# A change to a kernel

A Trainium2 kernel in raw Bass. Each change is traced through the code before it is run; then its result is given, and at the end why.

## The inputs

From the reference program:

~~~python
kernel_name = 'mk_early_fusion_embed_d1_tok_img768_r4_804004'
~~~

The reference program's inputs, by name, type and shape:

~~~text
x: float32 [64, 3, 64, 64]
x_txt: int32 [64, 77]
mask_BS_i1_0: int32 [64, 77]
pos_BS: int32 [64, 77]
mask_BS_i0_1: int32 [64, 77]
itok_BS_0_3: int32 [64, 77]
itok_BS_0_9: int32 [64, 77]
L0_tok_W: float32 [192, 768]
L0_tok_b: float32 [192]
L0_txt_W_word: float32 [30522, 192]
L0_txt_W_type: float32 [2, 192]
L0_txt_W_pos: float32 [128, 192]
L0_txt_W_match_ent: float32 [2, 192]
L0_txt_W_sf_ent: float32 [4, 192]
L0_txt_W_match_tok: float32 [2, 192]
L0_txt_W_sf_tok: float32 [4, 192]
L0_txt_W_etype: float32 [10, 192]
L0_txt_W_atype_ent: float32 [2, 192]
L0_txt_W_amatch: float32 [4, 192]
L0_txt_ln_gamma: float32 [192]
L0_txt_ln_beta: float32 [192]
L0_attn_w_qkv: float32 [192, 768]
L0_attn_temp: float32 [12, 1]
L0_attn_w_out: float32 [768, 192]
L0_attn_b_out: float32 [192]
L0_ffn_P: float32 [8, 192, 16]
L0_ffn_C: float32 [8, 64, 16]
L0_ffn_W1: float32 [8, 64, 16, 32]
L0_ffn_b1: float32 [8, 64, 32]
L0_ffn_W2: float32 [8, 64, 32, 16]
L0_ffn_b2: float32 [8, 64, 16]
L0_ffn_G1: float32 [128, 64]
L0_ffn_g1b: float32 [64]
L0_ffn_G2: float32 [64, 192]
L0_ffn_g2b: float32 [192]
~~~

## The kernel

This version passes the check below. Parts that the changes do not touch are left out, as marked.

~~~python
from contextlib import ExitStack
import numpy as np
import concourse.bass as bass
from concourse import mybir
from concourse.alu_op_type import AluOpType as ALU
ACT = mybir.ActivationFunctionType
AX = mybir.AxisListType
F32 = mybir.dt.float32
BF16 = mybir.dt.bfloat16
I32 = mybir.dt.int32
B = 64
NI, NT = 16, 77
N = NI + NT
TOK = B * N
D = 192
D1 = D - 128
KIN = 768
KC = KIN // 128
JJ = 11
TT = 112
SMALL = 26
HEADS, DH = 12, 64
INNER = HEADS * DH
CH = INNER // 128
UB = 4
UT = UB * N
ST = 124
SUB = UT // ST
UNITS = B // UB
S, R, M, H, G = 8, 16, 64, 32, 64
E = S * M
# ... lines 32 to 34 left out
EB, KH = M // 16, H // 8
PAIRS = S // 2
BLOCKS = 2 * EB
QUADS = BLOCKS * PAIRS
ZP = [0, 0, 0, 1, 1, 2]
# ... lines 40 to 46 stand in the diff
def wait(eng, sem, value):
    if isinstance(value, int) and value <= 0:
        return
    eng.wait_ge(sem, value)
def build(nc, t):
    with ExitStack() as ctx:
        def sem(name):
            return ctx.enter_context(nc.semaphore(name))
# ... lines 55 to 58 left out
        zq = nc.dram_tensor("z_parts", (3, S * R, TOK), BF16, kind="Internal").ap()
        bq = nc.dram_tensor("bias_codes", (S * R, TOK), F32, kind="Internal").ap()
        gq = nc.dram_tensor("gate_parts", (3, E, TOK), BF16, kind="Internal").ap()
        ident = sb("ident", [128, 128])
        w1s = sb("w1_stack", [ZROWS, E * H], BF16)
        w2p = sb("w2_pad", [128, S * 16, 32])
        b2p = sb("b2_pad", [128, PAIRS, 3, 32], BF16)
        sel = sb("sel", [128, 128], BF16)
        g1w = sb("g1w", [128, G])
        g1b = sb("g1b", [G, 1])
# ... lines 69 to 82 stand in the diff
                    names = "abcd"[:len(shape)]
                    ap = ap.rearrange(f"p ({' '.join(names)}) -> p {' '.join(names)}",
                                      **{n: k for n, k in zip(names, shape)})
                return ap
        banks = [ctx.enter_context(nc.psum_tensor(f"bank{i}", [128, 512], F32)) for i in range(2)]
# ... lines 88 to 95 stand in the diff
        wpos = c1(128, [D])
        wsmall = c1(SMALL, [D])
        rowidx = c1(SMALL, [1])
        iota_i = c1(128, [1], I32)
        iota_f = c1(128, [1])
        widx = c1(TT, [JJ * 4], I32)
        wnow = c1(TT, [2, 4], I32)
        pos_ids = c1(128, [B * NT], I32)
        small_ids = c1(SMALL, [B * NT], I32)
        word = c1(TT, [2, 4, D])
        ohp = c1(128, [2, 4, TT])
        ohs = c1(SMALL, [2, 4, TT])
        emb = c1(TT, [2, 4 * D])
        tst = c1(TT, [4, 6])
# ... lines 110 to 115 stand in the diff
        tbet = c1(TT, [D])
# ... lines 117 to 140 stand in the diff
        xb = c2(ST, [SUB, D])
        st = {k: c2(ST, [SUB, 6]) for k in "AG"}
# ... lines 143 to 146 left out
        xt0 = {k: c2(128, [UT]) for k in "AG"}
        xt1 = {k: c2(D1, [UT]) for k in "AG"}
        wv = c2(128, [CH, UT])
        wsq = c2(128, [CH, UT])
        wpi = c2(128, [CH, UT])
# ... lines 152 to 171 left out
        zr = c2(128, [UT])
        zh = c2(128, [3, UT], BF16)
        sc = c2(ST, [SUB, S, M + 8])
        v8 = c2(ST, [SUB, S, 8])
        v4 = c2(ST, [SUB, S, 8])
        mr = c2(ST, [SUB, S, M + 8])
        sd = c2(ST, [SUB, E])
        se = c2(ST, [SUB, E])
        gu = c2(ST, [SUB, E])
        gs = c2(ST, [SUB, S])
# ... lines 182 to 189 stand in the diff
        hid = c3(128, [4, KH, TN])
        gated = c3(128, [2, PAIRS, KH, TN])
# ... lines 192 to 196 left out
        outt = c3(ST, [2, TSUB, D])
        s_w = sem("weights_loaded")
# ... lines 199 to 208 stand in the diff
        s_tmul, s_to = sem("text_scaled"), sem("text_ready")
        s_todma = [sem("text_stored0"), sem("text_stored1")]
        s_ips, s_iev = sem("image_summed"), sem("image_copied")
        s_idma = [sem("image_stored0"), sem("image_stored1")]
        s_w2l = sem("attention_weights_loaded")
        s_c2 = sem("attention_constants")
        s_c2d = sem("attention_constants_dve")
# ... lines 216 to 250 left out
        def wait_apart(eng, *waits):
            held = [(sm, v if isinstance(v, int) else eng.to_reg(v)) for sm, v in waits]
            if any(not isinstance(v, int) for _, v in held):
                eng.wait_ge(s_const, 1)
            for sm, v in held:
                wait(eng, sm, v)
# ... lines 257 to 261 left out
        h0_b = h0.rearrange("(b n) d -> b n d", b=B)
        h0_u = h0.rearrange("(u s p) d -> u p s d", s=SUB, p=ST)
        h1_u = h1d.rearrange("(u s p) d -> u p s d", s=SUB, p=ST)
        h1_t = h1d.rearrange("(u s p) d -> u p s d", s=TSUB, p=ST)
        out_t = t["out"].rearrange("b n d -> (b n) d").rearrange("(u s p) d -> u p s d", s=TSUB, p=ST)
# ... lines 267 to 288 stand in the diff
            wait(eng, s_bd, 16 * UNITS)
# ... lines 290 to 342 stand in the diff
            def load_xr(u):
                wait_apart(sp, (s_xb, u))
# ... lines 345 to 348 left out
            def store_codes(u):
                wait_apart(sp, (s_z3, u + 1))
                for p in range(3):
                    sp.dma_start(zq[p, :, bass.ds(u * UT, UT)], zh[:, p]).then_inc(s_zd, 16)
            def store_gates(u):
                wait_apart(sp, (s_g3, SUB * (u + 1)))
                for p in range(3):
                    sp.dma_start(gq_w[p, :, :, bass.ds(u * UT, UT)], gh[:, p]).then_inc(s_gd, 16)
            def store_bias(u):
                wait_apart(sp, (s_bt, u + 1))
                sp.dma_start(bq[:, bass.ds(u * UT, UT)], bt).then_inc(s_bd, 16)
            def pass_sp(i):
# ... lines 361 to 368 left out
                if has(i - 3):
                    store_bias(i - 3)
# ... lines 371 to 376 stand in the diff
                pass_sp(i)
            for i in range(UNITS - 1, UNITS + 3):
                pass_sp(i)
            stage2_over(sp)
            def load_codes(tile, half):
                for i in range(6):
                    sp.dma_start(zst[R * i:R * i + R, half],
# ... lines 384 to 398 left out
            def store_out(tile, par):
                wait_apart(sp, (s_out, TSUB // 2 * (tile + 1)))
                sp.dma_start(out_t[tile], outt[:, par]).then_inc(s_od[par], 16)
# ... lines 402 to 408 left out
            for par in range(2):
                sp.sem_inc(s_od[par], 16)
# ... lines 411 to 432 left out
            for par in range(2):
                wait_apart(sp, (s_od[par], 16 * (TILES // 2 + 1)))
# ... lines 435 to 458 stand in the diff
                wait_apart(pool, (s_wnow, jj + 1))
                for bb in range(4):
# ... lines 461 to 544 stand in the diff
                p_.tensor_scalar_add(ve[k], mv[k][:, :, 1], eps).then_inc(s_ve[k], 1)
                pool.wait_ge(s_ve[k], u + 1)
                p_.tensor_tensor(rs[k], ve[k], mh2, ALU.pow).then_inc(s_rs[k], 1)
            def z_rest(u):
                pool.wait_ge(s_z1, u + 1)
                p_.tensor_tensor(zr, zf, zh[:, 0], ALU.subtract).then_inc(s_zr, 1)
            def z_part3(u):
                pool.wait_ge(s_z2, u + 1)
                p_.tensor_tensor(zh[:, 2], zr, zh[:, 1], ALU.subtract).then_inc(s_z3, 1)
            def shift(u, s):
                pool.wait_ge(s_v8, SUB * u + s + 1)
                wait(pool, s_se, SUB * u)
                p_.tensor_tensor(sd[:, s].rearrange("p (a b) -> p a b", a=S), sc[:, s, :, 0:M],
                                 v8[:, s, :, 0:1].to_broadcast([ST, S, M]), ALU.subtract).then_inc(s_sd, 1)
            def gates(u, s):
                pool.wait_ge(s_gr, SUB * u + s + 1)
                wait(pool, s_gt, SUB * u)
                p_.tensor_tensor(gg[:, s].rearrange("p (a b) -> p a b", a=S),
                                 gu[:, s].rearrange("p (a b) -> p a b", a=S),
                                 gr[:, s].unsqueeze(2).to_broadcast([ST, S, M]), ALU.mult).then_inc(s_gg, 1)
            def gate_part3(u, s):
                pool.wait_ge(s_g2, SUB * u + s + 1)
                p_.tensor_tensor(gh[:, 2, :, ST * s:ST * s + ST], grr[:, s],
                                 gh[:, 1, :, ST * s:ST * s + ST], ALU.subtract).then_inc(s_g3, 1)
            def w2_pi(u, c):
                pool.wait_ge(s_wpi, CH * u + c + 1)
                p_.tensor_tensor(w2pi[:, c], wpi[:, c], wv[:, c], ALU.mult).then_inc(s_w2pi, 1)
            def attended(u, c):
# ... lines 573 to 576 left out
                p_.tensor_tensor(o, o, natt[:, c].unsqueeze(2).to_broadcast([128, UB, N]), ALU.mult).then_inc(s_o, 1)
            def residual_biased(u):
                pool.wait_ge(s_xr, 16 * (u + 1))
                wait(pool, s_h1, u)
                p_.tensor_tensor(xb, xr, bout.unsqueeze(1).to_broadcast([ST, SUB, D]), ALU.add).then_inc(s_xb, 1)
# ... lines 582 to 617 left out
            pool.wait_ge(s_w2l, 16 * (6 + UB + S))
# ... lines 619 to 630 left out
            with pool.Fori(0, TILES) as tile:
                wait_apart(pool, (s_comb, tile + 1), (s_bl, 16 * (tile + 1)))
                p_.tensor_tensor(code, comb, bias_t, ALU.add).then_inc(s_cb, 1)
# ... lines 634 to 645 stand in the diff
                a_.copy(xt0[k], banks[0][:, 0:UT])
                a_.copy(xt1[k], banks[1][0:D1, 0:UT]).then_inc(s_xt_[k], 1)
            def w_copy(u, c):
                act.wait_ge(s_wp, CH * u + c + 1)
                wait(act, s_w2pi, CH * (u - 1) + c + 1)
                src = pair0[:, c % 2, 0:UT]
                a_.copy(wv[:, c], src).then_inc(s_wv, 1)
                for b in range(UB):
                    last = a_.activation(wsq[:, c, N * b:N * b + N], src[:, N * b:N * b + N], ACT.Square,
                                         accum_out=n2[:, c, b:b + 1])
                last.then_inc(s_wsq, 1)
            def copy_bias(u):
                act.wait_ge(s_bp, u + 1)
                wait(act, s_bd, 16 * u)
                a_.copy(bt, pair1[:, 0, 0:UT]).then_inc(s_bt, 1)
            def z_copies(u):
# ... lines 662 to 664 left out
                a_.copy(zf, pair1[:, 1, 0:UT]).then_inc(s_zf, 1)
                a_.copy(zh[:, 0], pair1[:, 1, 0:UT]).then_inc(s_z1, 1)
            def z_part2(u):
                act.wait_ge(s_zr, u + 1)
                a_.copy(zh[:, 1], zr).then_inc(s_z2, 1)
            def scores_copy(u, s):
# ... lines 671 to 673 left out
                a_.copy(sc[:, s, :, 0:M], banks[2][0:ST, :].rearrange("p (a b) -> p a b", a=S)).then_inc(s_sc, 1)
            def logits_exp(u):
                act.wait_ge(s_lm, u + 1)
                a_.activation(pe_, lg, ACT.Exp, bias=nmax, accum_out=psm).then_inc(s_pe, 1)
            def scores_exp(u, s):
                act.wait_ge(s_sd, SUB * u + s + 1)
                wait(act, s_gu, SUB * u)
                a_.activation(se[:, s], sd[:, s], ACT.Exp).then_inc(s_se, 1)
# ... lines 682 to 688 left out
            def gate_part2(u, s):
                act.wait_ge(s_grr, SUB * u + s + 1)
                a_.copy(gh[:, 1, :, ST * s:ST * s + ST], grr[:, s]).then_inc(s_g2, 1)
            def pass_act(i):
# ... lines 693 to 719 left out
                if has(g):
                    gate_part2(g, 0)
                    gate_part1(g, 1)
# ... lines 723 to 728 stand in the diff
            for i in range(UNITS, UNITS + 2):
                pass_act(i)
# ... lines 731 to 742 left out
            def copy_code(tile):
                act.wait_ge(s_code, QUADS * (tile + 1))
                a_.copy(comb, code_bank[:, 0:TN]).then_inc(s_comb, 1)
            def gelu_out(tile):
                act.wait_ge(s_f1, tile + 1)
                a_.activation(y1[0:G], out_bank[0:G, 0:TN], ACT.Gelu_apprx_tanh,
                              bias=g1b[:]).then_inc(s_y1, 1)
# ... lines 750 to 758 left out
            with act.Fori(1, TILES) as tile:
                tile_act(tile, False)
            copy_code(TILES - 1)
            gelu_out(TILES - 1)
# ... lines 763 to 768 stand in the diff
            v_.tensor_scalar(small_ids[0:2], small_ids[0:2], 0, None, ALU.is_gt).then_inc(s_cstd, 1)
            dve.wait_ge(s_cstd, 2)
            def onehots(jj, par):
                wait(dve, s_tps, jj - 1)
                v_.tensor_scalar(ohp[:, par].rearrange("p a b -> p (a b)"), pos_ids[:, bass.ds(jj * 448, 448)],
# ... lines 774 to 827 stand in the diff
                    last = v_.bn_stats(st[k][:, s], src[:, s])
                last.then_inc(s_st[k], 1)
            def bn_aggr(k, u):
                wait_apart(dve, (s_st[k], u + 1))
                for s in range(SUB):
                    last = v_.bn_aggr(mv[k][:, s], st[k][:, s])
                last.then_inc(s_mv[k], 1)
            def norm(k, u, src, s):
# ... lines 836 to 842 left out
            def top8(u, s):
                n = SUB * u + s
                wait_apart(dve, (s_sc, n + 1), (s_sd, SUB * u))
                for g in range(S):
                    last = v_.max(v8[:, s, g], sc[:, s, g, 0:M])
                last.then_inc(s_v8, 1)
# ... lines 849 to 851 left out
            def mark(u, s):
                wait_apart(dve, (s_v4, SUB * u + s + 1))
                for g in range(S):
                    last = v_.match_replace(mr[:, s, g], v4[:, s, g], sc[:, s, g], CHOSEN)
                last.then_inc(s_mr, 1)
            def raw(u, s):
# ... lines 858 to 861 left out
                v_.scalar_tensor_tensor(out=gu[:, s].rearrange("p (a b) -> p a b", a=S), in0=mr[:, s, :, 0:M],
                                        scalar=CHOSEN, in1=se[:, s].rearrange("p (a b) -> p a b", a=S),
                                        op0=ALU.is_equal, op1=ALU.mult).then_inc(s_gu, 1)
# ... lines 865 to 916 left out
            def head_weights(u):
                dve.wait_ge(s_inv, u + 1)
                for b in range(UB):
                    last = v_.tensor_tensor(lsel[:, b, :, 0:HEADS], maskh,
# ... lines 921 to 1028 left out
            def gate_quad(tile, quad):
# ... lines 1030 to 1032 left out
                if j == 0:
                    wait(dve, s_code, QUADS * tile + PAIRS * (block - 1))
                v_.tensor_tensor(gated[:, block % 2, j], hid[:, quad % 4],
                                 gate_banks[quad % 2][:, 0:TN].unsqueeze(1).to_broadcast([128, KH, TN]),
                                 ALU.mult).then_inc(s_gat, 1)
            def add_out(tile, half, par):
                dve.wait_ge(s_f2, 2 * tile + half + 1)
                if half == 0:
                    dve.wait_ge(s_h1l, 16 * (tile + 1))
                    if isinstance(tile, int):
                        dve.wait_ge(s_od[par], 16 * (tile // 2 + 1))
                    else:
                        wait(dve, s_od[par], 8 * (tile - par) + 16)
                v_.tensor_tensor(outt[:, par, 2 * half:2 * half + 2],
                                 out_bank[0:ST, 0:2 * D].rearrange("p (a b) -> p a b", a=2),
                                 h1t[:, 2 * half:2 * half + 2], ALU.add).then_inc(s_out, 1)
            def tile_dve(tile, par, first):
                for quad in range(QUADS):
                    gate_quad(tile, quad)
                    if not first:
                        for half in range(2):
                            if quad == OUT2_AT[half] + 1:
                                add_out(tile - 1, half, 1 - par)
            tile_dve(0, 0, True)
            with dve.Fori(0, (TILES - 2) // 2) as i:
                for k in range(2):
                    tile_dve(2 * i + 1 + k, 1 - k, False)
            tile_dve(TILES - 1, 1, False)
            add_out(TILES - 1, 0, 1)
            add_out(TILES - 1, 1, 1)
# ... lines 1063 to 1077 stand in the diff
                for bb in range(4):
                    o = (pair0, pair1)[par][0:TT, bb // 2, D * (bb % 2):D * (bb % 2) + D]
# ... lines 1080 to 1092 stand in the diff
                pe.wait_ge(s_xn[k], u + 1)
                wait(pe, *other_done)
                for s in range(SUB):
                    t_.transpose(banks[0][:, ST * s:ST * s + ST], xn[k][:, s, 0:128], ident[0:ST, 0:ST])
                    last = t_.transpose(banks[1][0:D1, ST * s:ST * s + ST], xn[k][:, s, 128:D],
                                        ident[0:ST, 0:ST])
                last.then_inc(s_tp[k], 1)
            def w_product(u, c):
# ... lines 1101 to 1108 left out
                t_.matmul(o, wq1[:, 128 * c:128 * c + 128], xt1["A"], start=False, stop=True).then_inc(s_wp, 1)
            def bias(u):
# ... lines 1111 to 1117 left out
            def z_product(u):
# ... lines 1119 to 1121 left out
                t_.matmul(pair1[:, 1, 0:UT], pz1, xt1["G"], start=False, stop=True).then_inc(s_z, 1)
            def scores(u, s):
# ... lines 1124 to 1127 left out
                t_.matmul(banks[2][0:ST, :], zf[:, ST * s:ST * s + ST], cbd, start=True, stop=True).then_inc(s_sp, 1)
            def logits(u):
                pe.wait_ge(s_L, u + 1)
                wait(pe, s_bt, u - 2)
                for b in range(UB):
                    for c in range(CH):
                        last = t_.matmul(pair1[32 * b:32 * b + 32, 0, 0:N], lsel[:, b, c],
                                         wsq[:, c, N * b:N * b + N], start=(c == 0), stop=(c == CH - 1))
                last.then_inc(s_lg, 1)
            def spread_pi(u, c):
# ... lines 1138 to 1142 left out
                for b in range(UB):
                    last = t_.matmul(pair0[:, c % 2, (N + 1) * b:(N + 1) * (b + 1)], headsel[:, b, c],
                                     pi, start=True, stop=True)
                last.then_inc(s_pb, 1)
            def gates_transposed(u, s):
                pe.wait_ge(s_z1, u + 1)
                pe.wait_ge(s_gg, SUB * u + s + 1)
                for q in range(4):
                    last = t_.transpose(gt_bank(s)[:, ST * q:ST * q + ST], gg[:, s, 128 * q:128 * q + 128],
                                        ident[0:ST, 0:ST])
                last.then_inc(s_gt, 1)
            def out_product(u, s):
# ... lines 1155 to 1160 left out
                for c in range(CH):
                    last = t_.matmul(o, wpi[:, c, ST * s:ST * s + ST], wout[:, c], start=(c == 0), stop=(c == CH - 1))
# ... lines 1163 to 1224 left out
            def spread(tile, quad):
# ... lines 1226 to 1229 left out
                rows = slice(64 * (j % 2), 64 * (j % 2) + 48)
# ... lines 1231 to 1292 left out
def kernel(**inputs):
# ... lines 1294 to 1300 left out
    tables = [("L0_txt_W_type", m10), ("L0_txt_W_match_tok", m10), ("L0_txt_W_match_ent", m01),
              ("L0_txt_W_sf_tok", i3), ("L0_txt_W_sf_ent", i3), ("L0_txt_W_etype", i9),
              ("L0_txt_W_atype_ent", m10)]
    rows = [a[n].shape[0] for n, _ in tables]
# ... lines 1305 to 1342 left out
~~~

## The check

Each version is built for the chip and then run in the instruction-level simulator with its race detector on. The run must end, and the outputs must be finite and agree with the reference within bounds. A version can fail by a data race, a semaphore race, a deadlock, NaN or inf, wrong values, a read of memory that it has not written, or a refusal by the build. The simulator fills memory that was never written with NaN and refuses most reads of bytes that still belong to an earlier tile. The race detector takes semaphore waits and drains, with what follows from them, as order. Queue order serves between TensorE's matmuls and transposes, except in the row-tile case below; on another engine it does not order a compute instruction's write after an earlier compute instruction's read, whatever the distance. It also counts as data races, when nothing orders them, two engines on one PSUM bank and 32-partition quadrant, reads included; two matmuls from different row tiles of one tiling mode into one bank and quadrant; and two Pool instructions in which different Q7 cores both read or both write the same 16 partitions, the cores being counted from each operand's start partition. A wait on an engine's compute instruction covers its earlier compute instructions. Most reads of SBUF or PSUM bytes last written under another tensor's name are refused, padding included.

## Change 1, to the kernel above

~~~diff
--- before.py
+++ after.py
@@ -40,7 +40,8 @@
 WP = [0, 1, 2, 0, 1, 0]
 ZROWS = 6 * R + 3
 SENTINEL = -3.0e38
-ARENA = 38000
+LATE = 28200
+ARENA = 38300
 CHOSEN = 3.0e38
 EPS_TXT, EPS_LN = 1e-12, 1e-5
 OUT1_AT, OUT2_AT = 8, (11, 13)
@@ -69,14 +70,14 @@
         g2w = sb("g2w", [G + 1, D])
         arena = sb("arena", [128, ARENA])
         class Carver:
-            def __init__(self):
-                self.at = 0
+            def __init__(self, start=0, end=ARENA):
+                self.at, self.end = start, end
             def __call__(self, rows, shape, dt=F32):
                 words = int(np.prod(shape)) * (2 if dt == BF16 else 4)
                 words = -(-words // 4)
                 ap = arena[0:rows, self.at:self.at + words]
                 self.at += words
-                assert self.at <= ARENA, self.at
+                assert self.at <= self.end, self.at
                 if dt != F32:
                     ap = ap.bitcast(dt)
                 if len(shape) > 1:
@@ -88,8 +89,12 @@
         pair0 = ctx.enter_context(nc.psum_tensor("pair0", [128, 2, 512], F32))
         pair1 = ctx.enter_context(nc.psum_tensor("pair1", [128, 2, 512], F32))
         banks += [ctx.enter_context(nc.psum_tensor(f"bank{i}", [128, 512], F32)) for i in range(6, 8)]
-        c1 = Carver()
+        c1 = Carver(0, LATE)
         xt = c1(128, [KC, B * NI])
+        cr = Carver(c1.at - KC * B * NI, c1.at)
+        w1f = cr(128, [2048])
+        w1r = cr(128, [2048])
+        w2f = cr(128, [2048])
         wtok = c1(128, [KC, D])
         tokb = c1(1, [D])
         ones_row = c1(1, [128])
@@ -110,6 +115,7 @@
         tmv = c1(TT, [4, 2])
         tve = c1(TT, [4])
         trs = c1(TT, [4])
+        tneg = c1(TT, [4])
         mhalf = c1(TT, [4])
         tnorm = c1(TT, [2, 4, D])
         tgam = c1(TT, [D])
@@ -117,24 +123,22 @@
         tmul = c1(TT, [4, D])
         tout = c1(TT, [2, 4, D])
         img = c1(128, [2, D])
-        w1f = c1(128, [2048])
-        w1r = c1(128, [2048])
-        w1h = c1(128, [3, 2048], BF16)
         b1f = c1(128, [128])
         b1r = c1(128, [128])
-        b1h = c1(128, [3, 128], BF16)
-        w2f = w1r
         b2f = c1(128, [PAIRS, R])
         b2r = c1(128, [PAIRS, R])
-        c2 = Carver()
-        wq0, wq1 = c2(128, [INNER]), c2(D1, [INNER])
-        wout = c2(128, [CH, D])
-        bout = c2(ST, [D])
-        tempc = c2(128, [1])
-        maskh = c2(128, [CH, HEADS])
-        headsel = c2(128, [UB, CH, 128])
-        pz0, pz1 = c2(128, [128]), c2(D1, [128])
-        cbd = c2(128, [E])
+        cl = Carver(LATE)
+        w1h = cl(128, [3, 2048], BF16)
+        b1h = cl(128, [3, 128], BF16)
+        wq0, wq1 = cl(128, [INNER]), cl(D1, [INNER])
+        wout = cl(128, [CH, D])
+        bout = cl(ST, [D])
+        tempc = cl(128, [1])
+        maskh = cl(128, [CH, HEADS])
+        headsel = cl(128, [UB, CH, 128])
+        pz0, pz1 = cl(128, [128]), cl(D1, [128])
+        cbd = cl(128, [E])
+        c2 = Carver(0, LATE)
         mh2 = c2(ST, [SUB])
         x0 = c2(ST, [SUB, D])
         xr = c2(ST, [SUB, D])
@@ -182,8 +186,9 @@
         gr = c2(ST, [SUB, S])
         gg = c2(ST, [SUB, E])
         grr = c2(128, [SUB, 4, ST])
-        gh = c2(128, [3, 4, UT], BF16)
-        bt = c2(128, [UT])
+        ct = Carver(LATE, LATE + 3 * 1024 + 3 * 64)
+        gh = ct(128, [3, 4, UT], BF16)
+        bt = ct(128, [UT])
         c3 = Carver()
         gst = c3(128, [8, 2, TN], BF16)
         zst = c3(ZROWS, [2, PAIRS, TN], BF16)
@@ -199,10 +204,15 @@
         s_w1f, s_w2f, s_b2f = sem("w1_raw_loaded"), sem("w2_raw_loaded"), sem("b2_raw_loaded")
         s_const = sem("pool_constants")
         s_cstd = sem("dve_constants")
-        s_split = sem("weight_split_steps")
+        s_zero = sem("constants_zeroed")
+        s_wc, s_ws = sem("w1_cast_to_part"), sem("w1_rest_taken")
+        s_bc, s_br = sem("b2_cast_to_part"), sem("b2_rest_taken")
+        s_w2c = sem("w2_placed")
         s_stack = sem("w1_stack_written")
         s_xt = sem("patches_loaded")
         s_tl = sem("text_tables_loaded")
+        s_ix = sem("word_ids_loaded")
+        s_tneg, s_xm = sem("means_negated"), sem("mean_taken_off")
         s_word = [sem("words_gathered0"), sem("words_gathered1")]
         s_oh, s_tps, s_emb, s_tst = sem("onehots_made"), sem("table_rows_summed"), sem("emb_summed"), sem("text_stats")
         s_tmv, s_tve, s_trs, s_tn = sem("text_moments"), sem("text_var_eps"), sem("text_rstd"), sem("text_normed")
@@ -267,22 +277,22 @@
         gq_w = gq.rearrange("p (q e) t -> p e q t", e=128)
         gq_r = gq.rearrange("p (j a o f b m) t -> p a o f b m j t", j=2, a=2, o=2, f=2, b=2)
         zq_r = zq.rearrange("p (j o r) t -> p o r j t", j=PAIRS, o=2)
-        s_b2s = sem("b2_rest")
         s_wnow = sem("word_indices_placed")
         s_bp, s_bt, s_bd, s_bl = (sem("bias_product"), sem("bias_copied"), sem("bias_stored"),
                                   sem("bias_loaded"))
         s_cb = sem("bias_added")
         def stage1_over(eng):
-            wait(eng, s_todma[0], 64 * 6)
-            wait(eng, s_todma[1], 64 * 5)
-            wait(eng, s_idma[0], 16 * 4)
-            wait(eng, s_idma[1], 16 * 4)
-            wait(eng, s_stack, 16 * 9)
-            wait(eng, s_split, 5)
-            wait(eng, s_b2s, 10)
+            eng.wait_ge(s_todma[0], 64 * 6)
+            eng.wait_ge(s_todma[1], 64 * 5)
+            eng.wait_ge(s_idma[0], 16 * 4)
+            eng.wait_ge(s_idma[1], 16 * 4)
+            eng.wait_ge(s_ws, 2)
+            eng.wait_ge(s_bc, 3)
+            eng.wait_ge(s_w2c, 1)
         def has(u):
             return not isinstance(u, int) or 0 <= u < UNITS
         def stage2_over(eng):
+            eng.wait_ge(s_stack, 16 * 9)
             wait(eng, s_h1d, 16 * UNITS)
             wait(eng, s_zd, 48 * UNITS)
             wait(eng, s_gd, 48 * UNITS)
@@ -290,53 +300,46 @@
         block = ctx.enter_context(nc.Block())
         @block.sync
         def _(sp):
-            sp.dma_start(wtok, t["tok_w"].rearrange("(c p) e -> p c e", p=128)).then_inc(s_xt, 16)
-            sp.dma_start(xt, t["x"].rearrange("(c p) n -> p c n", p=128)).then_inc(s_xt, 16)
-            sp.dma_start(tokb, t["tok_b"]).then_inc(s_xt, 16)
+            sp.dma_start(widx, t["word_ids"]).then_inc(s_ix, 16)
+            sp.dma_start(rowidx, t["row_index"]).then_inc(s_tl, 16)
+            sp.dma_start(small_ids, t["small_ids"]).then_inc(s_tl, 16)
             sp.dma_start(pos_ids, t["pos_ids"][0:1, :].to_broadcast([128, B * NT])).then_inc(s_tl, 16)
-            sp.dma_start(small_ids, t["small_ids"]).then_inc(s_tl, 16)
-            sp.dma_start(rowidx, t["row_index"]).then_inc(s_tl, 16)
             sp.dma_start(wpos, t["w_pos"]).then_inc(s_tl, 16)
             sp.dma_start(wsmall, t["w_small"]).then_inc(s_tl, 16)
             sp.dma_start(tgam, t["gamma"][0:1, :].to_broadcast([TT, D])).then_inc(s_tl, 16)
             sp.dma_start(tbet, t["beta"][0:1, :].to_broadcast([TT, D])).then_inc(s_tl, 16)
-            sp.dma_start(w1f, t["w1"]).then_inc(s_w1f, 16)
+            sp.dma_start(wtok, t["tok_w"].rearrange("(c p) e -> p c e", p=128)).then_inc(s_xt, 16)
+            sp.dma_start(tokb, t["tok_b"]).then_inc(s_xt, 16)
+            sp.dma_start(xt, t["x"].rearrange("(c p) n -> p c n", p=128)).then_inc(s_xt, 16)
             sp.dma_start(b1f, t["b1"]).then_inc(s_w1f, 16)
             sp.dma_start(b2f, t["b2"]).then_inc(s_b2f, 16)
             sp.dma_start(g1w[:], t["g1"]).then_inc(s_w, 16)
             sp.dma_start(g1b[:], t["g1b"]).then_inc(s_w, 16)
             sp.dma_start(g2w[0:G], t["g2"]).then_inc(s_w, 16)
             sp.dma_start(g2w[G:G + 1], t["g2b"]).then_inc(s_w, 16)
+            sp.dma_start(wq0, t["w_qkv"][0:128]).then_inc(s_w2l, 16)
+            sp.dma_start(wq1, t["w_qkv"][128:D]).then_inc(s_w2l, 16)
+            sp.dma_start(wout, t["w_out"].rearrange("(c p) e -> p c e", p=128)).then_inc(s_w2l, 16)
+            sp.dma_start(bout, t["b_out"][0:1, :].to_broadcast([ST, D])).then_inc(s_w2l, 16)
+            sp.dma_start(pz0, t["pz"][0:128]).then_inc(s_w2l, 16)
+            sp.dma_start(pz1, t["pz"][128:D]).then_inc(s_w2l, 16)
+            sp.wait_ge(s_zero, 1)
+            for b in range(UB):
+                sp.dma_start(tempc[32 * b:32 * b + HEADS], t["temp"]).then_inc(s_w2l, 16)
+            for s in range(S):
+                sp.dma_start(cbd[R * s:R * s + R, M * s:M * s + M], t["ct"][R * s:R * s + R]).then_inc(s_w2l, 16)
             def store_text(jj, par):
                 wait_apart(sp, (s_to, jj + 1))
                 for bb in range(4):
                     dst = h0_b[16 * bb:16 * bb + 16, bass.ds(NI + 7 * jj, 7), :]
                     sp.dma_start(dst, tout[:, par, bb]).then_inc(s_todma[par], 16)
             store_text(0, 0)
-            wait_apart(sp, (s_split, 4))
-            for i in range(6):
-                sp.dma_start(w1s[R * i:R * i + R].rearrange("r (s x) -> r s x", s=S),
-                             w1h[:, WP[i]]).then_inc(s_stack, 16)
-            for p in range(3):
-                sp.dma_start(w1s[6 * R + p:6 * R + p + 1], b1h[:, p]).then_inc(s_stack, 16)
-            sp.dma_start(w2f, t["w2"]).then_inc(s_w2f, 16)
             store_text(1, 1)
             store_text(2, 0)
             with sp.Fori(0, 4) as pr:
                 store_text(2 * pr + 3, 1)
                 store_text(2 * pr + 4, 0)
             stage1_over(sp)
-            sp.dma_start(wq0, t["w_qkv"][0:128]).then_inc(s_w2l, 16)
-            sp.dma_start(wq1, t["w_qkv"][128:D]).then_inc(s_w2l, 16)
-            sp.dma_start(wout, t["w_out"].rearrange("(c p) e -> p c e", p=128)).then_inc(s_w2l, 16)
-            sp.dma_start(bout, t["b_out"][0:1, :].to_broadcast([ST, D])).then_inc(s_w2l, 16)
-            sp.dma_start(pz0, t["pz"][0:128]).then_inc(s_w2l, 16)
-            sp.dma_start(pz1, t["pz"][128:D]).then_inc(s_w2l, 16)
-            wait_apart(sp, (s_c2d, 1))
-            for b in range(UB):
-                sp.dma_start(tempc[32 * b:32 * b + HEADS], t["temp"]).then_inc(s_w2l, 16)
-            for s in range(S):
-                sp.dma_start(cbd[R * s:R * s + R, M * s:M * s + M], t["ct"][R * s:R * s + R]).then_inc(s_w2l, 16)
             def load_x0(u):
                 wait_apart(sp, (s_xn["A"], u))
                 sp.dma_start(x0, h0_u[u]).then_inc(s_x0, 16)
@@ -371,6 +374,11 @@
                 if has(i - 1):
                     store_h1(i - 1)
             load_x0(0)
+            for i in range(6):
+                sp.dma_start(w1s[R * i:R * i + R].rearrange("r (s x) -> r s x", s=S),
+                             w1h[:, WP[i]]).then_inc(s_stack, 16)
+            for p in range(3):
+                sp.dma_start(w1s[6 * R + p:6 * R + p + 1], b1h[:, p]).then_inc(s_stack, 16)
             for i in range(4):
                 pass_sp(i)
             with sp.Fori(4, UNITS - 1) as i:
@@ -435,24 +443,9 @@
         @block.gpsimd
         def _(pool):
             p_ = nc.gpsimd
-            pool.dma_start(widx, t["word_ids"]).then_inc(s_word[0], 16)
             p_.iota(iota_i, pattern=[[0, 1]], base=0, channel_multiplier=1).then_inc(s_const, 1)
-            p_.memset(ident[:], 0.0).then_inc(s_const, 1)
-            p_.memset(sel[:], 0.0).then_inc(s_const, 1)
             p_.memset(ones_row, 1.0)
             p_.memset(mhalf, -0.5).then_inc(s_const, 1)
-            pool.wait_ge(s_const, 4)
-            p_.affine_select(out=ident[:], in_=ident[:], compare_op=ALU.not_equal, fill=1.0, base=0,
-                             pattern=[[-1, 128]], channel_multiplier=1).then_inc(s_const, 1)
-            for i in range(6):
-                a, p = divmod(i, 3)
-                pool.wait_ge(s_const, 5 + i)
-                v = sel[64 * a:64 * a + 48].rearrange("p (e h) -> p e h", e=16)
-                p_.affine_select(out=v, in_=v, compare_op=ALU.not_equal, fill=1.0, base=-16 * p,
-                                 pattern=[[-1, 16], [0, 8]], channel_multiplier=1).then_inc(s_const, 1)
-            pool.wait_ge(s_const, 11)
-            p_.memset(w2p[:], 0.0)
-            p_.memset(b2p[:], 0.0).then_inc(s_const, 1)
             def gather(jj, par):
                 wait_apart(pool, (s_emb, jj - 1))
                 p_.tensor_copy(wnow[:, par], widx[:, bass.ds(4 * jj, 4)]).then_inc(s_wnow, 1)
@@ -461,84 +454,52 @@
                     p_.indirect_dma_start(
                         word[:, par, bb], None, t["w_word"],
                         bass.IndirectOffsetOnAxis(ap=wnow[:, par, bb:bb + 1], axis=0)).then_inc(s_word[par], 16)
-            def text_rows(jj, par):
+            def text_rstd(jj):
                 wait_apart(pool, (s_tmv, jj + 1))
                 p_.tensor_scalar_add(tve, tmv[:, :, 1], EPS_TXT).then_inc(s_tve, 1)
                 pool.wait_ge(s_tve, jj + 1)
                 p_.tensor_tensor(trs, tve, mhalf, ALU.pow).then_inc(s_trs, 1)
-                pool.wait_ge(s_tn, jj + 1)
-                p_.tensor_tensor(tmul, tnorm[:, par], tgam.unsqueeze(1).to_broadcast([TT, 4, D]),
-                                 ALU.mult).then_inc(s_tmul, 1)
-                pool.wait_ge(s_tmul, jj + 1)
-                wait(pool, s_todma[par], use_count(jj, par))
-                p_.tensor_tensor(tout[:, par], tmul, tbet.unsqueeze(1).to_broadcast([TT, 4, D]),
-                                 ALU.add).then_inc(s_to, 1)
-            def use_count(jj, par):
-                if isinstance(jj, int):
-                    return 64 * (jj // 2)
-                return 32 * (jj - par)
-            pool.wait_ge(s_word[0], 16)
+            pool.wait_ge(s_ix, 16)
             gather(0, 0)
             gather(1, 1)
-            pool.wait_ge(s_tl, 16 * 7)
-            text_rows(0, 0)
-            pool.wait_ge(s_cstd, 3)
-            p_.tensor_tensor(w1r, w1f, w1h[:, 0], ALU.subtract)
-            p_.tensor_tensor(b1r, b1f, b1h[:, 0], ALU.subtract).then_inc(s_split, 1)
-            pool.wait_ge(s_split, 1)
-            p_.tensor_copy(w1h[:, 1], w1r)
-            p_.tensor_copy(b1h[:, 1], b1r).then_inc(s_split, 1)
-            pool.wait_ge(s_split, 2)
-            p_.tensor_tensor(w1h[:, 2], w1r, w1h[:, 1], ALU.subtract)
-            p_.tensor_tensor(b1h[:, 2], b1r, b1h[:, 1], ALU.subtract).then_inc(s_split, 2)
+            pool.wait_ge(s_zero, 1)
+            p_.affine_select(out=ident[:], in_=ident[:], compare_op=ALU.not_equal, fill=1.0, base=0,
+                             pattern=[[-1, 128]], channel_multiplier=1).then_inc(s_const, 1)
+            for i in range(6):
+                a, p = divmod(i, 3)
+                pool.wait_ge(s_const, 3 + i)
+                v = sel[64 * a:64 * a + 48].rearrange("p (e h) -> p e h", e=16)
+                p_.affine_select(out=v, in_=v, compare_op=ALU.not_equal, fill=1.0, base=-16 * p,
+                                 pattern=[[-1, 16], [0, 8]], channel_multiplier=1).then_inc(s_const, 1)
+            pool.wait_ge(s_const, 9)
+            text_rstd(0)
             gather(2, 0)
-            for jj in (1, 2):
-                text_rows(jj, jj % 2)
-                gather(jj + 2, jj % 2)
+            for o in range(2):
+                if o:
+                    pool.wait_ge(s_c2, o)
+                v = maskh[64 * o:64 * o + 64]
+                p_.affine_select(out=v, in_=v, compare_op=ALU.not_equal, fill=1.0, base=-o,
+                                 pattern=[[-2, CH], [1, HEADS]], channel_multiplier=0).then_inc(s_c2, 1)
+            text_rstd(1)
+            gather(3, 1)
+            for b in range(UB):
+                pool.wait_ge(s_c2, 2 + b)
+                v = headsel[32 * b:32 * b + 32, b].rearrange("p c (o d) -> p c o d", o=2)
+                p_.affine_select(out=v, in_=v, compare_op=ALU.not_equal, fill=1.0, base=0,
+                                 pattern=[[-2, CH], [-1, 2], [0, DH]], channel_multiplier=1).then_inc(s_c2, 1)
+            pool.wait_ge(s_c2, 6)
+            text_rstd(2)
+            gather(4, 0)
             with pool.Fori(0, 3) as pr:
                 for k in range(2):
                     jj = 2 * pr + 3 + k
-                    text_rows(jj, 1 - k)
+                    text_rstd(jj)
                     gather(jj + 2, 1 - k)
-            text_rows(9, 1)
-            text_rows(10, 0)
-            pool.wait_ge(s_w2f, 16)
-            w2v = w2f.rearrange("p (j o g r) -> p j o g r", j=PAIRS, o=2, g=16)
-            w2o = w2p[:].rearrange("p (j o g) c -> p j o g c", j=PAIRS, o=2)
-            pool.wait_ge(s_const, 12)
-            for o in range(2):
-                last = p_.tensor_copy(w2o[:, :, o, :, 16 * o:16 * o + 16], w2v[:, :, o])
-            last.then_inc(s_split, 1)
-            pool.wait_ge(s_b2f, 16)
-            src = b2f
-            done = 0
-            for part in range(3):
-                for o in range(2):
-                    rows = slice(64 * o, 64 * o + 64)
-                    p_.tensor_copy(b2p[rows, :, part, 16 * o:16 * o + 16], src[rows]).then_inc(s_b2s, 1)
-                    done += 1
-                    pool.wait_ge(s_b2s, done)
-                    if part < 2:
-                        p_.tensor_tensor(b2r[rows], src[rows], b2p[rows, :, part, 16 * o:16 * o + 16],
-                                         ALU.subtract).then_inc(s_b2s, 1)
-                        done += 1
-                        pool.wait_ge(s_b2s, done)
-                src = b2r
+            text_rstd(9)
+            text_rstd(10)
             stage1_over(pool)
-            p_.memset(maskh, 0.0)
-            p_.memset(headsel, 0.0)
             p_.memset(lsel, 0.0)
             p_.memset(mh2, -0.5).then_inc(s_c2, 1)
-            for o in range(2):
-                pool.wait_ge(s_c2, 1 + o)
-                v = maskh[64 * o:64 * o + 64]
-                p_.affine_select(out=v, in_=v, compare_op=ALU.not_equal, fill=1.0, base=-o,
-                                 pattern=[[-2, CH], [1, HEADS]], channel_multiplier=0).then_inc(s_c2, 1)
-            for b in range(UB):
-                pool.wait_ge(s_c2, 3 + b)
-                v = headsel[32 * b:32 * b + 32, b].rearrange("p c (o d) -> p c o d", o=2)
-                p_.affine_select(out=v, in_=v, compare_op=ALU.not_equal, fill=1.0, base=0,
-                                 pattern=[[-2, CH], [-1, 2], [0, DH]], channel_multiplier=1).then_inc(s_c2, 1)
             pool.wait_ge(s_c2, 7)
             def rstd(k, u, eps):
                 wait_apart(pool, (s_mv[k], u + 1), (s_xn[k], u))
@@ -634,12 +595,54 @@
         @block.scalar
         def _(act):
             a_ = nc.scalar
-            for k in range(8):
+            def image(k):
                 act.wait_ge(s_ips, k + 1)
                 wait(act, s_idma[k % 2], 16 * (k // 2))
                 a_.copy(img[:, k % 2], banks[k % 2][:, 0:D]).then_inc(s_iev, 1)
                 act.wait_ge(s_iev, k + 1)
                 act.dma_start(h0_b[8 * k:8 * k + 8, 0:NI, :], img[:, k % 2]).then_inc(s_idma[k % 2], 16)
+            def mean_off(jj):
+                act.wait_ge(s_tneg, jj + 1)
+                wait(act, s_tmul, jj - 1)
+                for bb in range(4):
+                    last = a_.activation(tnorm[:, jj % 2, bb], emb[:, jj % 2, D * bb:D * bb + D], ACT.Identity,
+                                         bias=tneg[:, bb:bb + 1])
+                last.then_inc(s_xm, 1)
+            def b2_part(part, src):
+                wait(act, s_br, part)
+                for o in range(2):
+                    rows = slice(64 * o, 64 * o + 64)
+                    last = a_.copy(b2p[rows, :, part, 16 * o:16 * o + 16], src[rows])
+                last.then_inc(s_bc, 1)
+            for jj in range(JJ):
+                mean_off(jj)
+                if jj < 4:
+                    image(2 * jj)
+                    image(2 * jj + 1)
+                if jj == 3:
+                    act.wait_ge(s_ips, 8)
+                    act.dma_start(w1f, t["w1"]).then_inc(s_w1f, 16)
+                    act.dma_start(w2f, t["w2"]).then_inc(s_w2f, 16)
+                if jj == 7:
+                    act.wait_ge(s_w1f, 32)
+                    a_.copy(w1h[:, 0], w1f)
+                    a_.copy(b1h[:, 0], b1f).then_inc(s_wc, 1)
+                    act.wait_ge(s_b2f, 16)
+                    act.wait_ge(s_zero, 1)
+                    b2_part(0, b2f)
+                if jj == 8:
+                    act.wait_ge(s_w2f, 16)
+                    w2v = w2f.rearrange("p (j o g r) -> p j o g r", j=PAIRS, o=2, g=16)
+                    w2o = w2p[:].rearrange("p (j o g) c -> p j o g c", j=PAIRS, o=2)
+                    for o in range(2):
+                        last = a_.copy(w2o[:, :, o, :, 16 * o:16 * o + 16], w2v[:, :, o])
+                    last.then_inc(s_w2c, 1)
+                if jj == 9:
+                    act.wait_ge(s_ws, 1)
+                    a_.copy(w1h[:, 1], w1r)
+                    a_.copy(b1h[:, 1], b1r).then_inc(s_wc, 1)
+                    b2_part(1, b2r)
+            b2_part(2, b2r)
             stage1_over(act)
             def xT(k, u):
                 act.wait_ge(s_tp[k], u + 1)
@@ -723,6 +726,8 @@
                     gate_part2(g, 1)
                     gate_part1(g, 2)
             for i in range(4):
+                if i == 2:
+                    act.wait_ge(s_stack, 16 * 9)
                 pass_act(i)
             with act.Fori(4, UNITS) as i:
                 pass_act(i)
@@ -763,6 +768,14 @@
         @block.vector
         def _(dve):
             v_ = nc.vector
+            v_.memset(ident[:], 0.0)
+            v_.memset(sel[:], 0.0)
+            v_.memset(tempc, 0.0)
+            v_.memset(cbd, 0.0)
+            v_.memset(maskh, 0.0)
+            v_.memset(headsel, 0.0)
+            v_.memset(b2p[:], 0.0)
+            v_.memset(w2p[:], 0.0).then_inc(s_zero, 1)
             dve.wait_ge(s_const, 1)
             v_.tensor_copy(iota_f, iota_i).then_inc(s_cstd, 1)
             dve.wait_ge(s_tl, 16 * 7)
@@ -774,54 +787,79 @@
                                  iota_f, None, ALU.is_equal)
                 v_.tensor_scalar(ohs[:, par].rearrange("p a b -> p (a b)"), small_ids[:, bass.ds(jj * 448, 448)],
                                  rowidx, None, ALU.is_equal).then_inc(s_oh, 1)
-            def words(jj, par, base=0):
+            def scaled(jj, par):
+                dve.wait_ge(s_xm, jj + 1)
+                dve.wait_ge(s_trs, jj + 1)
+                for bb in range(4):
+                    last = v_.scalar_tensor_tensor(out=tmul[:, bb], in0=tnorm[:, par, bb], scalar=trs[:, bb:bb + 1],
+                                                   in1=tgam, op0=ALU.mult, op1=ALU.mult)
+                last.then_inc(s_tmul, 1)
+            def shifted(jj, par):
+                dve.wait_ge(s_tmul, jj + 1)
+                wait(dve, s_todma[par], use_count(jj, par))
+                v_.tensor_tensor(tout[:, par], tmul, tbet.unsqueeze(1).to_broadcast([TT, 4, D]),
+                                 ALU.add).then_inc(s_to, 1)
+            def use_count(jj, par):
+                if isinstance(jj, int):
+                    return 64 * (jj // 2)
+                return 32 * (jj - par)
+            def text_step(jj, par):
+                old = not isinstance(jj, int) or jj > 0
+                if not isinstance(jj, int) or jj + 1 < JJ:
+                    onehots(jj + 1, 1 - par)
                 dve.wait_ge(s_tps, jj + 1)
                 if isinstance(jj, int):
-                    uses = jj // 2 + 1
-                    wait(dve, s_word[par], 64 * uses + (16 if par == 0 else 0))
+                    dve.wait_ge(s_word[par], 64 * (jj // 2 + 1))
                 else:
-                    wait(dve, s_word[par], 32 * (jj - par) + 64 + (16 if par == 0 else 0))
+                    dve.wait_ge(s_word[par], 32 * (jj - par) + 64)
                 v_.tensor_tensor(emb[:, par].rearrange("p (a b) -> p a b", a=2),
                                  (pair0, pair1)[par][0:TT, :, 0:2 * D],
                                  word[:, par].rearrange("p (a b) d -> p a (b d)", a=2), ALU.add).then_inc(s_emb, 1)
+                if old:
+                    scaled(jj - 1, 1 - par)
                 dve.wait_ge(s_emb, jj + 1)
                 for bb in range(4):
                     last = v_.bn_stats(tst[:, bb], emb[:, par, D * bb:D * bb + D])
                 last.then_inc(s_tst, 1)
+                if old:
+                    shifted(jj - 1, 1 - par)
                 wait_apart(dve, (s_tst, jj + 1))
                 for bb in range(4):
                     last = v_.bn_aggr(tmv[:, bb], tst[:, bb])
                 last.then_inc(s_tmv, 1)
-            def normed(jj, par):
-                dve.wait_ge(s_trs, jj + 1)
-                wait(dve, s_tmul, jj - 1)
-                for bb in range(4):
-                    last = v_.tensor_scalar(tnorm[:, par, bb], emb[:, par, D * bb:D * bb + D], tmv[:, bb, 0:1],
-                                            trs[:, bb:bb + 1], ALU.subtract, ALU.mult)
-                last.then_inc(s_tn, 1)
+                dve.wait_ge(s_tmv, jj + 1)
+                v_.tensor_scalar(tneg, tmv[:, :, 0], -1.0, None, ALU.mult).then_inc(s_tneg, 1)
             onehots(0, 0)
-            words(0, 0)
-            normed(0, 0)
-            dve.wait_ge(s_w1f, 32)
-            v_.tensor_copy(w1h[:, 0], w1f)
-            v_.tensor_copy(b1h[:, 0], b1f).then_inc(s_cstd, 1)
-            for jj in (1, 2):
-                onehots(jj, jj % 2)
-                words(jj, jj % 2)
-                normed(jj, jj % 2)
-            with dve.Fori(0, 4) as pr:
+            for jj in range(3):
+                text_step(jj, jj % 2)
+            with dve.Fori(0, 3) as pr:
                 for k in range(2):
-                    jj = 2 * pr + 3 + k
-                    onehots(jj, 1 - k)
-                    words(jj, 1 - k)
-                    normed(jj, 1 - k)
+                    text_step(2 * pr + 3 + k, 1 - k)
+            def b2_rest(part, src):
+                dve.wait_ge(s_bc, part + 1)
+                for o in range(2):
+                    rows = slice(64 * o, 64 * o + 64)
+                    last = v_.tensor_tensor(b2r[rows], src[rows], b2p[rows, :, part, 16 * o:16 * o + 16],
+                                            ALU.subtract)
+                last.then_inc(s_br, 1)
+            dve.wait_ge(s_wc, 1)
+            v_.tensor_tensor(b1r, b1f, b1h[:, 0], ALU.subtract)
+            v_.tensor_tensor(w1r, w1f, w1h[:, 0], ALU.subtract).then_inc(s_ws, 1)
+            b2_rest(0, b2f)
+            text_step(9, 1)
+            text_step(10, 0)
+            scaled(10, 0)
+            shifted(10, 0)
+            dve.wait_ge(s_wc, 2)
+            v_.tensor_tensor(b1h[:, 2], b1r, b1h[:, 1], ALU.subtract)
+            v_.tensor_tensor(w1h[:, 2], w1r, w1h[:, 1], ALU.subtract).then_inc(s_ws, 1)
+            dve.wait_ge(s_br, 1)
+            b2_rest(1, b2r)
             stage1_over(dve)
-            v_.memset(tempc, 0.0)
-            v_.memset(cbd, 0.0).then_inc(s_c2d, 1)
             v_.memset(sc[:, :, :, M:M + 8], SENTINEL)
             v_.memset(v4, SENTINEL).then_inc(s_c2d, 1)
             dve.wait_ge(s_c2, 7)
-            dve.wait_ge(s_c2d, 2)
+            dve.wait_ge(s_c2d, 1)
             dve.wait_ge(s_w2l, 16 * (6 + UB + S))
             def bn_stats(k, u, src):
                 for s in range(SUB):
@@ -1063,15 +1101,12 @@
         @block.tensor
         def _(pe):
             t_ = nc.tensor
-            pe.wait_ge(s_xt, 48)
-            pe.wait_ge(s_const, 5)
-            for k in range(8):
+            def image(k):
                 wait(pe, s_iev, k - 1)
                 for c in range(KC):
                     t_.matmul(banks[k % 2][:, 0:D], xt[:, c, 128 * k:128 * k + 128], wtok[:, c],
                               start=(c == 0), stop=False)
                 t_.matmul(banks[k % 2][:, 0:D], ones_row, tokb, start=False, stop=True).then_inc(s_ips, 1)
-            pe.wait_ge(s_tl, 16 * 7)
             def tables(jj, par):
                 pe.wait_ge(s_oh, jj + 1)
                 wait(pe, s_emb, jj - 1)
@@ -1080,13 +1115,21 @@
                     t_.matmul(o, ohp[:, par, bb], wpos, start=True, stop=False)
                     last = t_.matmul(o, ohs[:, par, bb], wsmall, start=False, stop=True)
                 last.then_inc(s_tps, 1)
+            pe.wait_ge(s_tl, 16 * 7)
             tables(0, 0)
             tables(1, 1)
-            tables(2, 0)
-            with pe.Fori(0, 4) as pr:
-                tables(2 * pr + 3, 1)
-                tables(2 * pr + 4, 0)
+            pe.wait_ge(s_xt, 48)
+            pe.wait_ge(s_const, 2)
+            for jj in range(2, 6):
+                image(2 * jj - 4)
+                image(2 * jj - 3)
+                tables(jj, jj % 2)
+            tables(6, 0)
+            with pe.Fori(0, 2) as pr:
+                tables(2 * pr + 7, 1)
+                tables(2 * pr + 8, 0)
             stage1_over(pe)
+            pe.wait_ge(s_const, 9)
             pe.wait_ge(s_c2, 7)
             pe.wait_ge(s_w2l, 16 * (6 + UB + S))
             def transposes(k, u, other_done):
~~~

### Trace

1. Hunks in order.
- `LATE` = 28200, `ARENA` = 38300; `Carver` gains bounds.
- `c1` capped at `LATE`; `w1f`, `w1r`, `w2f` alias `xt`; new `tneg`.
- `w1h`, `b1h` and the attention constants move to `cl` (from `LATE`); `c2` capped at `LATE`; `gh`, `bt` carved by `ct` over `w1h`/`b1h`.
- New semaphores `s_zero`, `s_wc`, `s_ws`, `s_bc`, `s_br`, `s_w2c`, `s_ix`, `s_tneg`, `s_xm`; `s_stack` wait moves to `stage2_over`.
- SP: loads reordered, stack DMAs after `load_x0(0)`.
- Pool: selects moved early, keeps only rstd and gathers.
- ACT: `mean_off`, images interleaved, weight casts; `s_stack` wait before `pass_act(2)`.
- DVE: memsets, `text_step`, rests.
- PE: images interleaved with tables.

2. Space, in words. `xt` is 6·1024 = 6144 = 3·2048, so `cr` fits exactly. `cl`: 3072+192+768+768+1152+192+1+72+3072+128+128+512 = 10057; 28200+10057 = 38257 ≤ 38300. `ct`: `gh` 3·4·372/2 = 2232, `bt` 372, 2604 ≤ 3264. `c1`: 6144, 1152, 192, 128, 192, 192, 3, 44, 8, 4928, 4928, 1536, 896, 896, 1536, 24, 24, 1536, 192, 192, 768, 1536, 384, 256, 128 sum to 27815 ≤ 28200. Lines of `c2` are left out, so its total cannot be formed. The arena grows by 1200 bytes.

3. Is `xt` dead before `w1f`/`w2f` land? ACT waits `act.wait_ge(s_ips, 8)` before both DMAs; the eighth increment is on PE's last image matmul, which covers earlier ones. `w1r` is written by DVE after `s_wc` ≥ 1, which follows `s_w1f` ≥ 32 and so that wait. `s_w1f` has two DMAs (`b1f`, `w1f`) and only 32 is waited. All aliases are views of one tensor, `arena`.

4. Constants. `s_const`: iota 1, `mhalf` 2, `ident` 3, six `sel` selects 4..9. Select i waits 3+i; final wait 9. PE waits 2 for `ones_row`, covered by the later memset, and 9 before transposes. `s_c2`: two `maskh` selects 1, 2; `headsel` b waits 2+b, ending at 6; `mh2` gives 7, matching the waits for 7. All the selects follow `pool.wait_ge(s_zero, 1)`, on the last DVE memset. SP waits `s_zero` before `tempc` and `cbd`; `s_w2l` totals 6+4+8 DMAs. `s_c2d` now has one increment and one wait for 1.

5. Pool neighbours. The first `maskh` select (partitions 0–63) follows `gather(2, 0)`, whose `wait_apart(pool, (s_wnow, jj + 1))` covers all earlier Pool instructions. The second select (start 64) waits `s_c2` ≥ 1. `text_rstd(1)` follows it: `tensor_scalar_add` on partitions 0–111 from start 0, while the select writes 64–127 counted as cores 0–3. Different cores then write partitions 64–79 (core 0 against core 4). Is there order? `text_rstd(1)` waits `s_tmv` ≥ 2, from DVE step 1. That step needs `s_word[1]`, `s_tps` 2, `s_trs` ≥ 1, `s_xm` ≥ 1; `s_trs` 1 comes from `text_rstd(0)`, which precedes the selects. Nothing in that chain follows the second `maskh` select, and `s_c2` ≥ 2 is waited only after `gather(3, 1)`.

6. Following that to the rule. The check counts "two Pool instructions in which different Q7 cores both read or both write the same 16 partitions, the cores being counted from each operand's start partition". `affine_select` on `maskh[64:128]` reads and writes 64–127 with cores 0–3; `p_.tensor_scalar_add(tve, tmv[:, :, 1], EPS_TXT)` reads and writes 0–111, partitions 64–111 with cores 4–6. No wait between them covers the select. The Trainium skill page "GPSIMD Engine Reference" states that consecutive Pool instructions are no barrier between cores. The bytes differ (`maskh` against `tve`, `tmv`), and the rule as worded speaks of partitions, not bytes. The neighbouring code treats it so: the `headsel` selects touch disjoint bytes and partitions, the earlier version waited after every `b2p` half, and here `pool.wait_ge(s_const, 9)` and `pool.wait_ge(s_c2, 6)` each stand between a last offset select and `text_rstd`, with no data reason. The matching `s_c2` ≥ 2 is absent before `text_rstd(1)`. A race on every schedule, if the rule is by partition.

7. DVE text chain. `onehots(jj+1)` waits `s_tps` ≥ jj, freeing `ohp[:, par]` from `tables(jj-1)`. `s_word[par]` counts: jj=0,1 wait 64; jj=3: 32·2+64 = 128; jj=8: 320; jj=10: 384. Gather jj+2 waits `s_emb` ≥ jj+1, so no later DMA fills an earlier count. Is `emb[:, par]` in step jj written while `mean_off(jj-2)` reads it? Step jj−1 ran `scaled(jj-2)` with `s_xm` ≥ jj−1. Its `bn_stats` reads are covered by `s_tst`. Step 1 has no predecessor on its slot.

8. Small statistics. `tneg` in step jj follows `s_xm` ≥ jj from `scaled(jj-1)`. `tmv` rewrite by `bn_aggr(jj)`: Pool's read is covered by `s_trs` ≥ jj; DVE's own `tneg` read by `s_xm` ≥ jj through `s_tneg`. `trs` rewrite needs `s_tmv` ≥ jj+1, on `bn_aggr`, later than `scaled(jj-1)`. `tmul` written by `scaled(jj-1)` after `shifted(jj-2)` read it: the wait `s_tmv` ≥ jj in step jj−1 covers that read. `tnorm[:, par]` in `mean_off(jj)` waits `s_tmul` ≥ jj−1. `tout` waits `s_todma` at 64·(jj//2).

9. Deadlock? `image(0)` on PE follows `tables(1)` and needs only loads. ACT `mean_off(0)`, then images 0, 1; PE images 2, 3 need `s_iev` 1, 2. `tables(5)` follows images 6, 7, needing `s_iev` 5, 6 after `mean_off(2)`, which of PE's tables needs none later than `tables(2)`. DVE's `s_wc` ≥ 1 after step 8 needs `mean_off(7)`, available. ACT jj=9 needs step 9, after `s_ws` 1 and `s_br` 1. `s_wc` 2 and `s_bc` 2 precede `mean_off(10)`; `b2_part(2)` waits `s_br` 2, given by `b2_rest(1)`. No cycle. Images use `banks[0..1]`, tables `pair0`/`pair1`: separate banks.

10. `b2_rest(1, b2r)` updates `b2r` in place after `s_bc` ≥ 2 and `s_br` ≥ 1; both inputs start at 64·o. `stage1_over` covers `s_ws` 2, `s_bc` 3, `s_w2c`.

11. `gh`/`bt` over `w1h`. The stack DMAs follow `stage1_over(sp)`. ACT waits `s_stack` ≥ 144 before `pass_act(2)`; Pool's `gate_part3` follows `s_g2` from ACT. Which pass first writes `gh` or `bt` is in lines left out.

12. Forecast. All counts and buffer reuses close except step 6: the second `maskh` select and `text_rstd(1)` run unordered with different cores on partitions 64–111. It is met early in stage 1, independent of schedule. The doubt is whether the detector needs shared bytes; if so, the version would pass, with the `w1f` load over `xt` closed by `act.wait_ge(s_ips, 8)`. A data race is expected.

Verdict before the run: it fails with a data race (chance of passing: 36 in 100).

### Result

The version failed with a data race.

~~~text
RaceCondition: Serialization hazard (Pool instruction with Q7 core 4 reading SBUF partitions 64-79 then Pool instruction with Q7 core 0 reading SBUF partitions 64-79): the earlier instruction completes at semaphore $118 >= 64 and engine Pool has only waited for $118 >= 0 when the current instruction issues; two Q7 cores both reading, or both writing, the same 16 SBUF partitions at the same time can corrupt data and hang the Pool engine (seen on trn2 hardware). Make the Pool engine wait for the earlier instruction's completion before it issues the current one.
Earlier instruction:
I-1142 :  PL DMACopy out=[dt.float32@arena_set+18487:[[38300, 112], [1, 192]]] in=[dt.float32@in_w_word_set:[[192, 30522], [1, 192]], dt.int32@arena_set+8050:[[38300, 112], [1, 1]], R[Pool_last_index_1140]] queue=qPoolDynamic mode=Copy oob_is_err=True cce_op=AluOpType.bypass single_packet=False ant_dge_precooked=False  update:S[words_gathered0]+=16
Current instruction:
I-1174 :  PL TensorScalarAffineSelect out=[dt.bfloat16@sel_set+8192:[[128, 48], [1, 128]]] in=[R[Pool_val_1065353216_1175], dt.bfloat16@sel_set+8192:[[128, 48], [1, 128]]] base=0 pattern=[[-1, 16], [0, 8]] channel_multiplier=1 compare_op=AluOpType.not_equal fill_value=nan  update:S[pool_constants]++1
~~~

## Trying a fix

The message pairs two Pool instructions. The earlier, I-1142, is a gather into `words_gathered0` whose offsets `wnow` lie on partitions 0-111, so core 4 reads 64-79. The current one, I-1174, is a `sel[64:112]` select: counted from 64, core 0 reads 64-79. The gather completes at `$118 >= 64`; Pool has waited for 0. The change put `gather(0, 0)` and `gather(1, 1)` before these selects; `s_wnow` covers the index copy, not the DMAs. Step 6 found a different pair. The same slip follows `gather(2, 0)` (`maskh`) and `gather(3, 1)` (`headsel`), and step 6's missing `s_c2` wait is one more. Pool must wait for 64 on both word semaphores, then 128 on each, and for `s_c2` 2. Waits keep the early gathers; moving selects ahead would delay them.

~~~diff
--- before.py
+++ after.py
@@ -466,4 +466,6 @@
             p_.affine_select(out=ident[:], in_=ident[:], compare_op=ALU.not_equal, fill=1.0, base=0,
                              pattern=[[-1, 128]], channel_multiplier=1).then_inc(s_const, 1)
+            pool.wait_ge(s_word[0], 64)
+            pool.wait_ge(s_word[1], 64)
             for i in range(6):
                 a, p = divmod(i, 3)
@@ -478,9 +480,12 @@
                 if o:
                     pool.wait_ge(s_c2, o)
+                    pool.wait_ge(s_word[0], 128)
                 v = maskh[64 * o:64 * o + 64]
                 p_.affine_select(out=v, in_=v, compare_op=ALU.not_equal, fill=1.0, base=-o,
                                  pattern=[[-2, CH], [1, HEADS]], channel_multiplier=0).then_inc(s_c2, 1)
+            pool.wait_ge(s_c2, 2)
             text_rstd(1)
             gather(3, 1)
+            pool.wait_ge(s_word[1], 128)
             for b in range(UB):
                 pool.wait_ge(s_c2, 2 + b)
~~~

Each gather adds four times 16, so 64 and 128 are full counts of gathers already issued, and no wait depends on later Pool work. Every offset select then starts with no gather or start-0 compute instruction open, and `s_c2` 2 closes the way back to `text_rstd(1)`. No space changes. The remaining risk is a later fault that the early stop hid, chiefly `bt` and `gh` over `w1h`, whose first pass is in lines left out. Chance of passing: 77 in 100.

The patched version passed the check.

The run confirms that the waits clear the message and that no later fault stopped the version. The patched version was not run on a chip. It cures the fault, giving up the overlap of the `sel` selects, the second `maskh` select and the `headsel` selects with open gathers; the first three `sel` selects and the first `headsel` select start at partition 0 and wait without need. In the try, "a gather into `words_gathered0`" is wrong: I-1142 writes `word`, and `words_gathered0` is the semaphore that its completion raises. No wait was tested alone, `s_c2` 2 included. The forecast's doubt about `bt` and `gh` rested on left-out lines.

## Why change 1 failed

The rule that decides is the check's: two Pool instructions in which different Q7 cores both read, or both write, the same 16 partitions need a completion wait or an explicit drain between them, shared bytes or not. Here both read. The original kernel ran the `sel` selects before any gather, closed by `pool.wait_ge(s_const, 11)`.

The message says that such a pair can corrupt data and hang the Pool engine. Whether this version would do harm on a chip was not run.

The trace in hindsight. Right rule, wrong pair. Step 6 decided the verdict, blaming the second `maskh` select against `text_rstd(1)`; the run stopped earlier, at a gather's index read against a `sel` select. Step 1 is false of `ident` and `sel`: "selects moved early". The change moved those selects behind `gather(0, 0)` and `gather(1, 1)`; only the `maskh` and `headsel` selects moved earlier. Step 4 counted the `sel` waits correctly but never set them against the gathers.

Step 5 is false: "covers all earlier Pool instructions". The `s_wnow` wait leaves indirect DMAs open, among them those of `gather(1, 1)`, which complete only at `s_word[1]` = 64. Step 12 is false: "close except step 6"; the `sel` pair was also open.

The result settles step 12's doubt: `wnow` and `sel` share no bytes. The patched version also orders step 6's pair, but that pair was not run alone. Step 9 is inexact in "needs only loads": `image(0)` also waits for `s_const` 2, which does not alter its conclusion. Step 11 left the first pass of `bt` and `gh` open, since its lines are left out.

To carry over. When Pool instructions are reordered, check each pair that can be in flight together, whichever of the two comes first. The pair needs a completion wait or an explicit drain where the operands' start partitions put different Q7 cores on the same 16 partitions, both reading or both writing. Indirect DMAs are included: their index reads count as finished only at the DMA's own semaphore.
